# A change to a kernel

A Trainium2 kernel in Tile. Each change is traced through the code before it is run; then its result is given, and at the end why.

## The inputs

From the reference program:

~~~python
kernel_name = 'mk_conv_preact_d2_conv_nhwc768_00b6f5'
~~~

The reference program's inputs, by name, type and shape:

~~~text
x: float32 [4, 32, 32, 768]
L0_conv_Wq: float32 [768, 768]
L0_conv_bq: float32 [768]
L0_conv_Wk: float32 [768, 768]
L0_conv_bk: float32 [768]
L0_conv_Wv: float32 [768, 768]
L0_conv_bv: float32 [768]
L0_conv_Wp: float32 [768, 768]
L0_conv_bp: float32 [768]
L0_conv_rel_h: float32 [63, 64]
L0_conv_rel_w: float32 [63, 64]
L1_conv_w_qkv: float32 [2304, 768]
L1_conv_b_qkv: float32 [2304]
L1_conv_w_pool_q: float32 [3, 3, 1, 64]
L1_conv_w_pool_k: float32 [3, 3, 1, 64]
L1_conv_w_pool_v: float32 [3, 3, 1, 64]
L1_conv_g_q: float32 [64]
L1_conv_b_q: float32 [64]
L1_conv_g_k: float32 [64]
L1_conv_b_k: float32 [64]
L1_conv_g_v: float32 [64]
L1_conv_b_v: float32 [64]
L1_conv_rel_pos_h: float32 [127, 64]
L1_conv_rel_pos_w: float32 [127, 64]
L1_conv_w_proj: float32 [768, 768]
L1_conv_b_proj: float32 [768]
~~~

## The kernel

This version passes the check below.

~~~python
from contextlib import ExitStack
import numpy as np
import concourse.bass as bass
import concourse.tile as tile
from concourse import mybir
from concourse._compat import with_exitstack
F32 = mybir.dt.float32
AF = mybir.ActivationFunctionType
ALU = mybir.AluOpType
AX = mybir.AxisListType
PSUM = bass.MemoryType.PSUM
P = 128
B = 4
S = 32
T = S * S
C = 768
NC = C // P
D = 64
HALF = T // 2
QC = 512
NKT = T // P
SCALE = D**-0.5
EPS = 1e-5
BIAS = (0, 24)
TAPS = 48
LN = 75
NSMALL = 81
IDENT, GROUP, CENTRE, HEADS, ONES = 0, P, 2 * P, 3 * P, 3 * P + 2
NCONST = 3 * P + 2 + D
LIMIT = 1e15
@with_exitstack
def two_layers(ctx: ExitStack, tc: tile.TileContext, keep, x_in, wqkv, wproj, rels, blocks, vrow, small, const, onehot, out):
    nc = tc.nc
    pool = lambda name, bufs, **kw: ctx.enter_context(tc.tile_pool(name=name, bufs=bufs, **kw))
    fixed = pool("fixed", 1)
    dram = pool("dram", 1, space=bass.MemoryType.DRAM)
    xnp = pool("xnp", 2)
    wp = pool("wp", 2)
    work = pool("work", 2)
    one = pool("one", 1)
    stat = pool("stat", 3)
    ps_s = pool("ps_s", 2, space=PSUM)
    ps_av = pool("ps_av", 2, space=PSUM)
    ps_m = pool("ps_m", 2, space=PSUM)
    def bank(name):
        return ps_m.tile([P, 512], F32, tag="bank", name=name)
    def halves(ps, a, b, start=True, stop=True):
        for lo in (0, D):
            nc.tensor.matmul(ps[lo : lo + D], a[:, lo : lo + D], b, start=start, stop=stop)
    nc.scalar.preload_act_table_set("natural_log_exp_and_others")
    E = mybir.EngineType
    ctx.enter_context(tc.manual_schedule(engines={E.PE, E.DVE, E.Activation, E.Pool}))
    cst = fixed.tile([P, NCONST], F32, tag="cst", name="cst")
    nc.sync.dma_start(cst, const)
    ident = cst[:, IDENT : IDENT + P]
    sm = fixed.tile([P, NSMALL], F32, tag="sm", name="sm")
    nc.sync.dma_start(sm, small)
    def col(c, lo=0, hi=P):
        return sm[lo:hi, c : c + 1]
    def rsqrt(v, n, name):
        ln = stat.tile([P, n], F32, tag=f"ln{n}", name=f"ln_{name}")
        nc.scalar.activation(ln, v, AF.Ln)
        r = stat.tile([P, n], F32, tag=f"r{n}", name=f"r_{name}")
        nc.scalar.activation(r, ln, AF.Exp, scale=-0.5)
        t = stat.tile([P, n], F32, tag=f"t{n}", name=f"t_{name}")
        nc.vector.tensor_mul(t, r, r)
        nc.vector.tensor_mul(t, t, v)
        nc.vector.tensor_scalar(t, t, -0.5, 1.5, ALU.mult, ALU.add)
        nc.vector.tensor_mul(r, r, t)
        return r
    stages = [(b0 + k, layer) for b0 in range(0, B, 2) for layer in range(2) for k in range(2)]
    items = [(b, layer, hp) for b, layer in stages for hp in range(NC)]
    mid = [dram.tile([C, T], F32, tag=f"mid{b}", name=f"mid{b}") for b in range(B)]
    def rows(x):
        return x.rearrange("(p n) t -> p n t", n=NC)
    xns = {}
    weights = {}
    uses = [(i, s) for i in range(len(items)) for s in range(3)]
    uses.sort(key=lambda u: (u[0] - 1) * 16 + ((0, 5, 10), (-8, -5, 0))[items[u[0]][1]][u[1]])
    def load_xn(stage):
        b, layer = stage
        xn = xnp.tile([P, NC, T], F32, tag="xn", name="xn")
        src = rows(mid[b] if layer else x_in[b])
        for n in range(NC):
            nc.sync.dma_start(xn[:, n, :], src[:, n, :])
        xns[stage] = xn
    def load_weights(n):
        if n >= len(uses):
            return
        i, s = uses[n]
        _, layer, hp = items[i]
        if layer == 0 and s == 2:
            bv = wp.tile([P, P], F32, tag="bv", name="bv")
            nc.sync.dma_start(bv, vrow[:, hp * P : (hp + 1) * P].to_broadcast([P, P]))
            weights[i, "bv"] = bv
        w = wp.tile([P, NC, P], F32, tag="wqkv", name="wqkv_t", bufs=4)
        nc.sync.dma_start(w, wqkv[layer, hp, :, s])
        weights[i, s] = w
    def group_norm(stage):
        xn = xns[stage]
        st = stat.tile([P, NC * 2, 6], F32, tag="bn", name="bn", bufs=1)
        for n in range(NC):
            for h in range(2):
                nc.vector.bn_stats(st[:, 2 * n + h, :], xn[:, n, h * HALF : (h + 1) * HALF])
            if n in (1, 3):
                yield
        mv = stat.tile([P, 2], F32, tag="mv", name="mv")
        nc.vector.bn_aggr(mv, st.rearrange("p a b -> p (a b)"))
        yield
        group = cst[:, GROUP : GROUP + P]
        ps = bank("gn_mean")
        nc.tensor.matmul(ps[:, 0:1], group, mv[:, 0:1], start=True, stop=True)
        mean = stat.tile([P, 1], F32, tag="gmean", name="gmean")
        nc.vector.tensor_copy(mean, ps[:, 0:1])
        d = stat.tile([P, 1], F32, tag="gd", name="gd")
        nc.vector.tensor_sub(d, mv[:, 0:1], mean)
        nc.vector.scalar_tensor_tensor(d, d, d, mv[:, 1:2], ALU.mult, ALU.add)
        yield
        ps = bank("gn_var")
        nc.tensor.matmul(ps[:, 0:1], group, d, start=True, stop=True)
        v = stat.tile([P, 1], F32, tag="gv", name="gv")
        nc.vector.tensor_scalar(v, ps[:, 0:1], EPS, None, ALU.add)
        yield
        r = rsqrt(v, 1, "gn")
        yield
        for n in range(NC):
            nc.vector.tensor_scalar(xn[:, n, :], xn[:, n, :], mean, r, ALU.subtract, ALU.mult)
            if n % 2:
                yield
    load_xn(stages[0])
    sk = fixed.tile([P, NSMALL], F32, tag="sk", name="sk")
    nc.vector.tensor_scalar(sk, sm, SCALE, None, ALU.mult)
    pbias = fixed.tile([P, NC], F32, tag="pbias", name="pbias")
    kaugs, pads = [], []
    for i in range(2):
        kaug = fixed.tile([P, 2, T], F32, tag=f"kaug{i}", name=f"kaug{i}")
        for j in range(2):
            nc.sync.dma_start(kaug[D:P, j, :], onehot)
        kaugs.append(kaug)
        pad = fixed.tile([P, S + 2, S + 2], F32, tag=f"pad{i}", name=f"pad{i}")
        nc.gpsimd.memset(pad, 0.0)
        pads.append(pad)
    seen = fixed.tile([P, 2 * len(items) * (T // QC)], F32, tag="seen", name="seen")
    n_pads = [0]
    class Pair:
        def __init__(self, i):
            self.i = i
            self.b, self.layer, self.hp = items[i]
            self.y, self.pad, self.sq, self.c = {}, {}, {}, {}
            self.kaug = kaugs[i % 2]
        def load_table(self, g):
            self.rel = wp.tile([P, 2, S // 2, D], F32, tag="rel", name="rel", bufs=1)
            nc.sync.dma_start(self.rel, blocks[self.layer, :, :, g * (S // 2) : (g + 1) * (S // 2), :])
        def column(self, s):
            return BIAS[self.layer] + 6 * s + self.hp
        def product(self, s, h):
            xn, w = xns[self.b, self.layer], weights[self.i, s]
            ps = bank("qkv")
            for n in range(NC):
                halves(ps, w[:, n, :], xn[:, n, h * HALF : (h + 1) * HALF], n == 0, n == NC - 1)
            if h:
                load_weights(uses.index((self.i, s)) + 4)
            return ps
        def plain_v(self, h):
            if h == 0:
                self.vt = work.tile([P, NKT, P], F32, tag="vt", name="vt")
            xn, w = xns[self.b, self.layer], weights[self.i, 2]
            ps = bank("v")
            tiles = range(h * (NKT // 2), (h + 1) * (NKT // 2))
            for t, g in enumerate(tiles):
                for n in range(NC):
                    halves(
                        ps[:, t * P : (t + 1) * P], xn[:, n, g * P : (g + 1) * P], w[:, n, :], n == 0, n == NC - 1
                    )
            if h:
                load_weights(uses.index((self.i, 2)) + 4)
            nc.vector.tensor_tensor(
                self.vt[:, tiles.start : tiles.stop, :], ps.rearrange("p (a c) -> p a c", c=P),
                weights[self.i, "bv"].unsqueeze(1).to_broadcast([P, NKT // 2, P]), ALU.add,
            )
        def put_q(self, ps, h, scale, bias):
            cols = slice(h * HALF, (h + 1) * HALF)
            if h == 0:
                self.q = work.tile([P, T], F32, tag="q", name="q", bufs=NC + 2)
                self.qaug = work.tile([P, 2, T], F32, tag="qaug", name="qaug")
            nc.scalar.activation(self.q[:, cols], ps, AF.Identity, bias=bias, scale=scale)
            for j in range(2):
                nc.sync.dma_start(self.qaug[:D, j, cols], self.q[j * D : (j + 1) * D, cols])
        def put_k(self, ps, h, scale, bias):
            cols = slice(h * HALF, (h + 1) * HALF)
            for j in range(2):
                rows = slice(j * D, (j + 1) * D)
                part = lambda v: v if isinstance(v, float) else v[rows]
                nc.scalar.activation(
                    self.kaug[:D, j, cols], ps[rows, :], AF.Identity, bias=part(bias), scale=part(scale)
                )
        def plain(self, s, h):
            ps = self.product(s, h)
            c = self.column(s)
            if s == 0:
                self.put_q(ps, h, 1.0, col(c))
            else:
                self.put_k(ps, h, SCALE, sk[:, c : c + 1])
        def padded(self, s, h):
            if h == 0:
                self.pad[s] = pads[n_pads[0] % 2]
                n_pads[0] += 1
            ps = self.product(s, h)
            r = h * (S // 2) + 1
            nc.scalar.activation(
                self.pad[s][:, r : r + S // 2, 1 : S + 1], ps.rearrange("p (a b) -> p a b", b=S),
                AF.Identity, bias=col(self.column(s)),
            )
        def taps(self, s, lo, hi):
            if lo == 0:
                self.y[s] = work.tile([P, T], F32, tag="y", name="y")
            y3 = self.y[s].rearrange("p (a b) -> p a b", b=S)
            for t in range(lo, hi):
                window = self.pad[s][:, t // 3 : t // 3 + S, t % 3 : t % 3 + S]
                tap = col(TAPS + 9 * s + t)
                if t == 0:
                    nc.vector.tensor_scalar(y3, window, tap, None, ALU.mult)
                else:
                    nc.vector.scalar_tensor_tensor(y3, window, tap, y3, ALU.mult, ALU.add)
        def centre(self, s):
            y = self.y[s]
            self.c[s] = c = one.tile([P, T], F32, tag="c", name="c")
            self.sq[s] = sq = one.tile([P, T], F32, tag="sq", name="sq")
            for h in range(2):
                cols = slice(h * HALF, (h + 1) * HALF)
                ps = bank("ln_c")
                for t in range(NKT // 2):
                    g = h * (NKT // 2) + t
                    halves(ps[:, t * P : (t + 1) * P], y[:, g * P : (g + 1) * P], cst[:, CENTRE : CENTRE + P])
                nc.scalar.activation(sq[:, cols], ps, AF.Square)
                nc.scalar.copy(c[:, cols], ps)
        def squares(self, s):
            self.v = v = stat.tile([P, 2 * NKT], F32, tag="lnv", name="lnv")
            nc.vector.tensor_reduce(v, self.sq[s].rearrange("p (a d) -> p a d", d=D), AX.X, ALU.add)
            nc.vector.tensor_scalar(v, v, 1.0 / D, EPS, ALU.mult, ALU.add)
        def norm(self, s):
            r = rsqrt(self.v, 2 * NKT, "ln")
            c = self.c[s].rearrange("p (a d) -> p a d", d=D)
            dst = c
            if s == 2:
                self.vt = work.tile([P, NKT, P], F32, tag="vt", name="vt")
                dst = self.vt.rearrange("p t (j d) -> p (t j) d", d=D)
            nc.vector.tensor_tensor(dst, c, r.unsqueeze(2).to_broadcast([P, 2 * NKT, D]), ALU.mult)
        def back(self, s, h):
            ps = bank("ln_t")
            for t in range(NKT // 2):
                g = h * (NKT // 2) + t
                nc.tensor.transpose(ps[:, t * P : (t + 1) * P], self.c[s][:, g * P : (g + 1) * P], ident)
            g = LN + 2 * s
            if s == 0:
                self.put_q(ps, h, col(g), col(g + 1))
            else:
                self.put_k(ps, h, sk[:, g : g + 1], sk[:, g + 1 : g + 2])
        def positions(self, g):
            rel = self.rel
            ps = bank("rel")
            for k in range(S // 2):
                at = g * (S // 2) + k
                q = self.q.rearrange("p (a b) -> p a b", b=S)
                for i, of_line in enumerate((q[:, at, :], q[:, :, at])):
                    nc.tensor.matmul(
                        ps[i * D : (i + 1) * D, k * S : (k + 1) * S],
                        rel[:, i, k, :], of_line, start=True, stop=True,
                    )
            if g == 0:
                self.load_table(1)
            for j in range(2):
                lo = j * S
                nc.scalar.copy(self.qaug[D : D + S, j, g * HALF : (g + 1) * HALF], ps[lo : lo + S, :])
                by_col = self.qaug[D + S : P, j, :].rearrange("p (a b) -> p b a", b=S)
                nc.scalar.copy(
                    by_col[:, g * (S // 2) : (g + 1) * (S // 2), :],
                    ps[D + lo : D + lo + S, :].rearrange("p (b a) -> p b a", a=S),
                )
        def plan(self):
            Q, K, V = 0, 1, 2
            if not self.layer:
                return [
                    (0, lambda: (self.load_table(0), self.plain(Q, 0))),
                    (1, lambda: self.plain(Q, 1)),
                    (3, lambda: self.positions(0)),
                    (5, lambda: self.plain(K, 0)),
                    (6, lambda: self.plain(K, 1)),
                    (8, lambda: self.positions(1)),
                    (10, lambda: self.plain_v(0)),
                    (13, lambda: self.plain_v(1)),
                ]
            pieces = [
                (-8, lambda: self.padded(Q, 0)),
                (-7, lambda: self.padded(Q, 1)),
                (-5, lambda: self.padded(K, 0)),
                (-4, lambda: self.padded(K, 1)),
                (0, lambda: self.padded(V, 0)),
                (1, lambda: self.padded(V, 1)),
                (2, lambda: self.centre(Q)),
                (3, lambda: self.squares(Q)),
                (4, lambda: self.norm(Q)),
                (4, lambda: self.load_table(0)),
                (5, lambda: self.back(Q, 0)),
                (6, lambda: self.back(Q, 1)),
                (7, lambda: self.centre(K)),
                (8, lambda: self.squares(K)),
                (9, lambda: self.norm(K)),
                (10, lambda: self.positions(0)),
                (10, lambda: self.back(K, 0)),
                (11, lambda: self.back(K, 1)),
                (13, lambda: self.centre(V)),
                (13, lambda: self.positions(1)),
                (14, lambda: self.squares(V)),
                (15, lambda: self.norm(V)),
            ]
            taps = (
                (Q, -6, (1, 3, 3, 1, 1)),
                (K, -1, (1, 3, 3, 1, 1)),
                (V, 4, (1, 1, 1, 1, 3, 2)),
            )
            for s, r, counts in taps:
                lo = 0
                for n in counts:
                    pieces.append((r, lambda s=s, lo=lo, n=n: self.taps(s, lo, lo + n)))
                    r, lo = r + 1, lo + n
            return pieces
    late = []
    found = ()
    def attend(pair, os):
        qaug, kaug, vt, q = pair.qaug, pair.kaug, pair.vt, pair.q
        os.append(q)
        nonlocal found
        for c in range(T // QC):
            cols = slice(c * QC, (c + 1) * QC)
            av = ps_av.tile([P, QC], F32, tag="av", name="av")
            acc = work.tile([P, 2, QC], F32, tag="acc", name="acc", bufs=1)
            def weigh(kt, e, before, av=av, acc=acc, cols=cols):
                for j in range(2):
                    nc.tensor.matmul(
                        av[j * D : (j + 1) * D, :], vt[:, kt, j * D : (j + 1) * D], e[:, j, :],
                        start=(kt == 0), stop=(kt == NKT - 1),
                    )
                if kt == 1:
                    nc.vector.tensor_tensor(acc, before, e, ALU.add)
                elif kt:
                    nc.vector.tensor_tensor(acc, acc, e, ALU.add)
            def sums(acc=acc):
                z = bank("z")
                for j in range(2):
                    nc.tensor.matmul(
                        z[j * D : (j + 1) * D, :], cst[:, ONES : ONES + D], acc[:, j, :],
                        start=True, stop=True,
                    )
                t = work.tile([P, QC], F32, tag="t", name="t", bufs=1)
                nc.vector.tensor_scalar(t, z, 1e18, 1e-18, ALU.min, ALU.max)
                return z, t
            def inverse(z, t, c=c):
                at = 2 * (pair.i * (T // QC) + c)
                inv = work.tile([P, QC], F32, tag="inv", name="inv", bufs=1)
                nc.scalar.activation(inv, t, AF.Ln)
                nc.scalar.activation(inv, inv, AF.Exp, scale=-1.0, accum_out=seen[:, at : at + 1])
                nc.scalar.activation(z, t, AF.Copy, accum_out=seen[:, at + 1 : at + 2])
                return t, inv
            def result(t, inv, av=av, cols=cols):
                nc.vector.scalar_tensor_tensor(t, t, -1.0, inv, ALU.mult, ALU.mult)
                nc.vector.scalar_tensor_tensor(inv, t, 2.0, inv, ALU.add, ALU.mult)
                if pair.layer:
                    nc.vector.tensor_tensor(inv, av, inv, ALU.mult)
                    nc.vector.scalar_tensor_tensor(q[:, cols], inv, col(LN + 4), q[:, cols], ALU.mult, ALU.add)
                else:
                    nc.vector.tensor_tensor(q[:, cols], av, inv, ALU.mult)
            before = None
            for kt in range(NKT):
                ps = ps_s.tile([P, 2, QC], F32, tag="s", name="s")
                for j in range(2):
                    halves(ps[:, j, :], kaug[:, j, kt * P : (kt + 1) * P], qaug[:, j, cols])
                e = work.tile([P, 2, QC], F32, tag="e", name="e", bufs=4)
                nc.scalar.activation(e, ps, AF.Exp)
                if late:
                    late.pop(0)()
                late.insert(0, lambda kt=kt, e=e, before=before, weigh=weigh: weigh(kt, e, before))
                before = e
                yield
                if len(late) > 1:
                    found = late.pop(1)(*found)
                if kt == NKT - 1:
                    late.extend((sums, inverse, result))
                    found = ()
    def project(stage, os):
        b, layer = stage
        src, dst = rows(mid[b] if layer else x_in[b]), rows(out[b] if layer else mid[b])
        for m in range(NC):
            w = wp.tile([P, NC, P], F32, tag="wproj", name="wproj_t")
            nc.sync.dma_start(w, wproj[layer, :, :, m, :].rearrange("h p q -> p h q"))
            bias = col(BIAS[layer] + 18 + m)
            if layer:
                if b == 0:
                    ps = bank("pbias")
                    for n in range(NC):
                        nc.tensor.matmul(ps[:, 0:1], w[:, n, :], col(LN + 5), start=(n == 0), stop=(n == NC - 1))
                    nc.vector.tensor_tensor(pbias[:, m : m + 1], ps[:, 0:1], bias, ALU.add)
                bias = pbias[:, m : m + 1]
            for h in range(2):
                cols = slice(h * HALF, (h + 1) * HALF)
                x = wp.tile([P, HALF], F32, tag="x", name="x")
                nc.sync.dma_start(x, src[:, m, cols])
                ps = bank("proj")
                for n in range(NC):
                    halves(ps, w[:, n, :], os[n][:, cols], n == 0, n == NC - 1)
                nc.vector.scalar_tensor_tensor(x, ps, bias, x, ALU.add, ALU.add)
                nc.sync.dma_start(dst[:, m, cols], x)
                yield
    events = {}
    def at(step, piece):
        events.setdefault(step, []).append(piece)
    n_steps = NKT * (T // QC)
    oss = [[] for _ in stages]
    for k in range(1, len(stages)):
        first = (k - 1) * NC * n_steps
        at(first + n_steps, lambda k=k: load_xn(stages[k]))
        norm = group_norm(stages[k])
        for r in range(10):
            at(first + 2 * n_steps + 2 + 3 * r, lambda norm=norm: next(norm, None))
    pairs = [Pair(i) for i in range(len(items))]
    for i, pair in enumerate(pairs):
        for r, piece in pair.plan():
            at((i - 1) * n_steps + r, piece)
    for n in range(4):
        load_weights(n)
    for k, stage in enumerate(stages):
        steps = project(stage, oss[k])
        first = (k + 1) * NC * n_steps
        for r in range(2 * NC):
            at(first + 3 + r, lambda steps=steps: next(steps, None))
    for _ in group_norm(stages[0]):
        pass
    for step in sorted(e for e in events if e < 0):
        for piece in events.pop(step):
            piece()
    step = 0
    for i, pair in enumerate(pairs):
        for _ in attend(pair, oss[i // NC]):
            for piece in events.pop(step, ()):
                piece()
            step += 1
    late.pop(0)()
    for part in late:
        found = part(*found)
    for step in sorted(events):
        for piece in events.pop(step):
            piece()
    total = stat.tile([P, 1], F32, tag="total", name="total")
    nc.vector.tensor_reduce(total, seen, AX.X, ALU.add)
    good = stat.tile([P, 1], F32, tag="good", name="good")
    nc.vector.tensor_scalar(good, total, LIMIT, None, ALU.is_lt)
    ps = bank("good")
    nc.tensor.matmul(ps[:1, :1], cst[:, ONES : ONES + 1], good, start=True, stop=True)
    bad = keep.tile([1, 1], mybir.dt.int32, tag="bad", name="bad")
    nc.vector.tensor_scalar(bad, ps[:1, :1], -1.0, 1.0 * P, ALU.mult, ALU.add)
    return bad
@with_exitstack
def general(ctx: ExitStack, tc: tile.TileContext, bad, x_in, wqkv, wproj, rels, blocks, vrow, small, const, onehot, out):
    nc = tc.nc
    QS = 256
    n_bad = nc.values_load(bad, min_val=0, max_val=2 * P)
    ctx.enter_context(tc.If(n_bad > 0))
    pool = lambda name, bufs, **kw: ctx.enter_context(tc.tile_pool(name=name, bufs=bufs, **kw))
    work = pool("g_work", 1)
    ps_s = pool("g_ps_s", 1, space=PSUM)
    ps_m = pool("g_ps_m", 2, space=PSUM)
    def sb(shape, name):
        return work.tile(shape, F32, tag=name, name=f"g_{name}")
    def bank(name):
        return ps_m.tile([P, 512], F32, tag="bank", name=f"g_{name}")
    cst = sb([P, NCONST], "cst")
    nc.sync.dma_start(cst, const)
    ident = cst[:, IDENT : IDENT + P]
    sm = sb([P, NSMALL], "sm")
    nc.sync.dma_start(sm, small)
    rel = sb([D, 4, 2 * S - 1], "rel")
    nc.sync.dma_start(rel, rels.rearrange("t d r -> d t r"))
    kaug = sb([P, 2, T], "kaug")
    for j in range(2):
        nc.sync.dma_start(kaug[D:P, j, :], onehot)
    pad = sb([P, S + 2, S + 2], "pad")
    nc.gpsimd.memset(pad, 0.0)
    x = sb([P, NC, T], "x")
    xn = sb([P, NC, T], "xn")
    y = sb([P, T], "y")
    sq = sb([P, T], "sq")
    qaug = sb([P, 2, T], "qaug")
    vt = sb([P, NKT, P], "vt")
    e = sb([P, T], "e")
    pt = sb([P, 2, NKT, QS], "pt")
    o = sb([P, QS], "o")
    w = sb([P, 3, NC, P], "w")
    wo = sb([P, NC, P], "wo")
    bias3 = sb([P, 3], "bias3")
    def col(c, lo=0, hi=P):
        return sm[lo:hi, c : c + 1]
    def rsqrt(v, n):
        r, t = sb([P, n], f"r{n}"), sb([P, n], f"t{n}")
        nc.scalar.activation(r, v, AF.Ln)
        nc.scalar.activation(r, r, AF.Exp, scale=-0.5)
        nc.vector.tensor_mul(t, r, r)
        nc.vector.tensor_mul(t, t, v)
        nc.vector.tensor_scalar(t, t, -0.5, 1.5, ALU.mult, ALU.add)
        nc.vector.tensor_mul(r, r, t)
        return r
    def group_norm():
        st, mv = sb([P, NC * 2, 6], "bn"), sb([P, 2], "mv")
        for n in range(NC):
            for h in range(2):
                nc.vector.bn_stats(st[:, 2 * n + h, :], x[:, n, h * HALF : (h + 1) * HALF])
        nc.vector.bn_aggr(mv, st.rearrange("p a b -> p (a b)"))
        group = cst[:, GROUP : GROUP + P]
        ps = bank("mean")
        nc.tensor.matmul(ps[:, 0:1], group, mv[:, 0:1], start=True, stop=True)
        mean, d, v = sb([P, 1], "mean"), sb([P, 1], "d"), sb([P, 1], "v")
        nc.vector.tensor_copy(mean, ps[:, 0:1])
        nc.vector.tensor_sub(d, mv[:, 0:1], mean)
        nc.vector.scalar_tensor_tensor(d, d, d, mv[:, 1:2], ALU.mult, ALU.add)
        ps = bank("var")
        nc.tensor.matmul(ps[:, 0:1], group, d, start=True, stop=True)
        nc.vector.tensor_scalar(v, ps[:, 0:1], EPS, None, ALU.add)
        r = rsqrt(v, 1)
        for n in range(NC):
            nc.vector.tensor_scalar(xn[:, n, :], x[:, n, :], mean, r, ALU.subtract, ALU.mult)
    def layer_norm(s):
        for h in range(2):
            cols = slice(h * HALF, (h + 1) * HALF)
            ps = bank("ln_c")
            nc.tensor.matmul(ps, cst[:, CENTRE : CENTRE + P], y[:, cols], start=True, stop=True)
            nc.scalar.activation(sq[:, cols], ps, AF.Square)
            nc.scalar.activation(y[:, cols], ps, AF.Copy, scale=col(LN + 2 * s))
        ps = bank("ln_v")
        for t in range(NKT):
            nc.tensor.matmul(
                ps[:, 2 * t : 2 * t + 2], sq[:, t * P : (t + 1) * P], cst[:, HEADS : HEADS + 2],
                start=True, stop=True,
            )
        v = sb([P, 2 * NKT], "lnv")
        nc.vector.tensor_scalar(v, ps[:, : 2 * NKT], EPS, None, ALU.add)
        r = rsqrt(v, 2 * NKT)
        wide = sq.rearrange("p (a d) -> p a d", d=D)
        nc.vector.tensor_copy(wide, r.unsqueeze(2).to_broadcast([P, 2 * NKT, D]))
        for h in range(2):
            ps = bank("ln_r")
            for t in range(NKT // 2):
                g = h * (NKT // 2) + t
                nc.tensor.transpose(ps[:, t * P : (t + 1) * P], sq[:, g * P : (g + 1) * P], ident)
            cols = slice(h * HALF, (h + 1) * HALF)
            nc.vector.tensor_tensor(y[:, cols], y[:, cols], ps, ALU.mult)
        nc.vector.tensor_scalar(y, y, col(LN + 2 * s + 1), None, ALU.add)
    def prepare(layer):
        y3 = y.rearrange("p (a b) -> p a b", b=S)
        for s in (2, 0, 1):
            for h in range(2):
                cols = slice(h * HALF, (h + 1) * HALF)
                ps = bank("qkv")
                for n in range(NC):
                    nc.tensor.matmul(ps, w[:, s, n, :], xn[:, n, cols], start=(n == 0), stop=(n == NC - 1))
                r = h * (S // 2) + 1
                to = pad[:, r : r + S // 2, 1 : S + 1] if layer else y3[:, r - 1 : r - 1 + S // 2, :]
                nc.scalar.activation(
                    to, ps.rearrange("p (a b) -> p a b", b=S), AF.Identity, bias=bias3[:, s : s + 1]
                )
            if layer:
                for t in range(9):
                    window = pad[:, t // 3 : t // 3 + S, t % 3 : t % 3 + S]
                    tap = col(TAPS + 9 * s + t)
                    if t == 0:
                        nc.vector.tensor_scalar(y3, window, tap, None, ALU.mult)
                    else:
                        nc.vector.scalar_tensor_tensor(y3, window, tap, y3, ALU.mult, ALU.add)
                layer_norm(s)
            if s == 2:
                for t in range(NKT):
                    ps = bank("v_t")
                    nc.tensor.transpose(ps[:, :P], y[:, t * P : (t + 1) * P], ident)
                    nc.scalar.copy(vt[:, t, :], ps[:, :P])
            for j in range(2):
                lo, hi = j * D, (j + 1) * D
                if s == 0:
                    nc.vector.tensor_copy(qaug[:D, j, :], y[lo:hi, :])
                elif s == 1:
                    nc.vector.tensor_scalar(kaug[:D, j, :], y[lo:hi, :], SCALE, None, ALU.mult)
        q4 = qaug.rearrange("p j (a b) -> p j a b", b=S)
        by_row = q4.rearrange("p j a b -> p a j b")
        by_col = q4.rearrange("p j a b -> p b j a")
        for g in range(S // 8):
            ps = bank("rel")
            for k in range(8):
                at = 8 * g + k
                lo, hi = S - 1 - at, 2 * S - 1 - at
                nc.tensor.matmul(
                    ps[D : D + S, k * 2 * S : (k + 1) * 2 * S],
                    rel[:, 2 * layer, lo:hi], q4[:D, :, at, :], start=True, stop=True,
                )
                nc.tensor.matmul(
                    ps[D + S : P, k * 2 * S : (k + 1) * 2 * S],
                    rel[:, 2 * layer + 1, lo:hi], q4[:D, :, :, at], start=True, stop=True,
                )
            split = ps.rearrange("p (k j c) -> p k j c", k=8, j=2)
            nc.scalar.copy(by_row[D : D + S, 8 * g : 8 * g + 8], split[D : D + S])
            nc.vector.tensor_copy(by_col[D + S : P, 8 * g : 8 * g + 8], split[D + S : P])
    def attend(layer):
        for c in range(T // QS):
            cols = slice(c * QS, (c + 1) * QS)
            for j in range(2):
                for t in range(QS // P):
                    q0 = c * QS + t * P
                    ps = ps_s.tile([P, 2, 512], F32, tag="s", name="g_s")
                    for h in range(2):
                        nc.tensor.matmul(
                            ps[:, h, :], qaug[:, j, q0 : q0 + P], kaug[:, j, h * HALF : (h + 1) * HALF],
                            start=True, stop=True,
                        )
                    flat = ps.rearrange("p a b -> p (a b)")
                    top, total, inv = sb([P, 1], "top"), sb([P, 1], "total"), sb([P, 1], "inv")
                    nc.vector.tensor_reduce(top, flat, AX.X, ALU.max, negate=True)
                    nc.scalar.activation(e, flat, AF.Exp, bias=top, accum_out=total)
                    nc.vector.reciprocal(inv, total)
                    nc.vector.tensor_scalar(e, e, inv, None, ALU.mult)
                    for kt in range(NKT):
                        tp = bank("tp")
                        nc.tensor.transpose(tp[:, :P], e[:, kt * P : (kt + 1) * P], ident)
                        nc.scalar.copy(pt[:, j, kt, t * P : (t + 1) * P], tp[:, :P])
            av = bank("av")
            for kt in range(NKT):
                for j in range(2):
                    nc.tensor.matmul(
                        av[j * D : (j + 1) * D, :QS], vt[:, kt, j * D : (j + 1) * D], pt[:, j, kt, :],
                        start=(kt == 0), stop=(kt == NKT - 1),
                    )
            if layer:
                for j in range(2):
                    lo, hi = j * D, (j + 1) * D
                    nc.vector.tensor_tensor(o[lo:hi, :], av[lo:hi, :QS], qaug[:D, j, cols], ALU.add)
            else:
                nc.vector.tensor_copy(o, av[:, :QS])
            for m in range(NC):
                ps = bank("proj")
                nc.tensor.matmul(ps[:, :QS], wo[:, m, :], o, start=True, stop=True)
                nc.vector.tensor_tensor(x[:, m, cols], ps[:, :QS], x[:, m, cols], ALU.add)
    with tc.For_i(0, B) as b:
        nc.sync.dma_start(x, x_in[b].rearrange("(p n) t -> p n t", n=NC))
        for layer in range(2):
            group_norm()
            for m in range(NC):
                nc.vector.tensor_scalar(x[:, m, :], x[:, m, :], col(BIAS[layer] + 18 + m), None, ALU.add)
            with tc.For_i(0, NC) as hp:
                nc.sync.dma_start(w, wqkv[layer, hp])
                nc.sync.dma_start(wo, wproj[layer, hp])
                by_pair = small[:, BIAS[layer] : BIAS[layer] + 18].rearrange("p (s h) -> p h s", h=NC)
                nc.sync.dma_start(bias3, by_pair[:, hp, :])
                prepare(layer)
                attend(layer)
        nc.sync.dma_start(out[b].rearrange("(p n) t -> p n t", n=NC), x)
def _laid_out(inp):
    f = {k: np.asarray(v) for k, v in inp.items()}
    x = np.ascontiguousarray(f["x"].reshape(B, T, C).transpose(0, 2, 1))
    w0 = np.stack([f[f"L0_conv_W{k}"].reshape(P, NC, NC, P) for k in "qkv"])
    w0 = w0.transpose(3, 1, 0, 2, 4)
    w1 = f["L1_conv_w_qkv"].reshape(3, NC, P, P, NC).transpose(1, 3, 0, 4, 2)
    p0 = f["L0_conv_Wp"].reshape(NC, P, P, NC).transpose(0, 1, 3, 2)
    p1 = f["L1_conv_w_proj"].reshape(P, NC, NC, P).transpose(2, 3, 1, 0)
    n = 2 * S - 1
    names = ("L0_conv_rel_h", "L0_conv_rel_w", "L1_conv_rel_pos_h", "L1_conv_rel_pos_w")
    rels = np.stack([f[k][:n][::-1].T for k in names])
    blocks = np.zeros((2, 2, D, 2, S, 2, S), np.float32)
    for at in range(S):
        window = rels[:, :, S - 1 - at : n - at].reshape(2, 2, D, S).transpose(0, 2, 1, 3)
        for j in range(2):
            blocks[:, j, :, :, at, j] = window
    cols = [f[f"L0_conv_b{k}"].reshape(NC, P).T for k in "qkv"]
    cols += [f["L0_conv_bp"].reshape(P, NC)]
    cols += [f["L1_conv_b_qkv"].reshape(3 * NC, P).T, f["L1_conv_b_proj"].reshape(P, NC)]
    cols += [np.tile(f[f"L1_conv_w_pool_{k}"].reshape(9, D).T, (2, 1)) for k in "qkv"]
    for k in "qkv":
        cols += [np.tile(f[f"L1_conv_{v}_{k}"].reshape(D, 1), (2, 1)) for v in "gb"]
    eye = np.eye(P, dtype=np.float32)
    head = np.kron(np.eye(2), np.full((D, D), 1.0 / D))
    const = np.zeros((P, NCONST), np.float32)
    const[:, IDENT : IDENT + P] = eye
    const[:, GROUP : GROUP + P] = np.kron(np.eye(P // 4), np.full((4, 4), 0.25))
    const[:, CENTRE : CENTRE + P] = eye - head
    const[:, HEADS : HEADS + 2] = np.kron(np.eye(2), np.full((D, 1), 1.0 / D))
    const[:, ONES : ONES + D] = 1.0
    key = np.arange(T)
    onehot = np.concatenate([np.arange(S)[:, None] == key // S, np.arange(S)[:, None] == key % S])
    return {
        "x": x,
        "wqkv": np.ascontiguousarray(np.stack([w0, w1])),
        "wproj": np.ascontiguousarray(np.stack([p0, p1])),
        "rels": np.ascontiguousarray(rels),
        "blocks": blocks.reshape(2, P, 2, S, D),
        "vrow": np.ascontiguousarray(f["L0_conv_bv"].reshape(1, C)),
        "small": np.ascontiguousarray(np.concatenate(cols, axis=1)),
        "const": const,
        "onehot": onehot.astype(np.float32),
    }
def kernel(**inputs):
    import concourse.bacc as bacc
    from concourse.bass_utils import run_bass_kernel_spmd
    nc = bacc.Bacc("TRN2", target_bir_lowering=False, num_devices=1)
    arrays = {f"in_{k}": v for k, v in _laid_out(inputs).items()}
    args = [nc.dram_tensor(k, v.shape, mybir.dt.from_np(v.dtype), kind="ExternalInput").ap() for k, v in arrays.items()]
    out = nc.dram_tensor("out_0", (B, C, T), F32, kind="ExternalOutput").ap()
    with tile.TileContext(nc) as tc, tc.tile_pool(name="keep", bufs=1) as keep:
        bad = two_layers(tc, keep, *args, out)
        general(tc, bad, *args, out)
    r = run_bass_kernel_spmd(nc, [arrays], core_ids=[0])
    got = r.results[0]["out_0"]
    return np.ascontiguousarray(got.transpose(0, 2, 1)).reshape(B, S, S, C)
~~~

## The check

Each version is built for the chip and then run in the instruction-level simulator with its race detector on. The run must end, and the outputs must be finite and agree with the reference within bounds. A version can fail by a data race, a semaphore race, a deadlock, NaN or inf, wrong values, a read of memory that it has not written, or a refusal by the build. The simulator fills memory that was never written with NaN and refuses most reads of bytes that still belong to an earlier tile. Tile gives a tile its slot at its first write; tiles of one tag take their slots in the order in which the code first writes them, while other ready work may be reordered; a deadlock over slots is found when the kernel is built.

## Change 1, to the kernel above

~~~diff
--- before.py
+++ after.py
@@ -5,6 +5,8 @@
 from concourse import mybir
 from concourse._compat import with_exitstack
 F32 = mybir.dt.float32
+F32R = mybir.dt.float32r
+I32 = mybir.dt.int32
 AF = mybir.ActivationFunctionType
 ALU = mybir.AluOpType
 AX = mybir.AxisListType
@@ -76,7 +78,7 @@
     xns = {}
     weights = {}
     uses = [(i, s) for i in range(len(items)) for s in range(3)]
-    uses.sort(key=lambda u: (u[0] - 1) * 16 + ((0, 5, 10), (-8, -5, 0))[items[u[0]][1]][u[1]])
+    uses.sort(key=lambda u: (u[0] - 1) * 16 + ((0, 5, 11), (-8, -4, 2))[items[u[0]][1]][u[1]])
     def load_xn(stage):
         b, layer = stage
         xn = xnp.tile([P, NC, T], F32, tag="xn", name="xn")
@@ -93,7 +95,7 @@
             bv = wp.tile([P, P], F32, tag="bv", name="bv")
             nc.sync.dma_start(bv, vrow[:, hp * P : (hp + 1) * P].to_broadcast([P, P]))
             weights[i, "bv"] = bv
-        w = wp.tile([P, NC, P], F32, tag="wqkv", name="wqkv_t", bufs=4)
+        w = wp.tile([P, NC, P], F32, tag="wqkv", name="wqkv_t", bufs=3)
         nc.sync.dma_start(w, wqkv[layer, hp, :, s])
         weights[i, s] = w
     def group_norm(stage):
@@ -131,12 +133,13 @@
     sk = fixed.tile([P, NSMALL], F32, tag="sk", name="sk")
     nc.vector.tensor_scalar(sk, sm, SCALE, None, ALU.mult)
     pbias = fixed.tile([P, NC], F32, tag="pbias", name="pbias")
-    kaugs, pads = [], []
+    ones = fixed.tile([P, T], F32R, tag="ones", name="ones")
+    plain = one.tile([P, T], F32, tag="whole", name="plain")
+    for j in range(2):
+        nc.sync.dma_start(plain[j * D : (j + 1) * D, :], onehot)
+    nc.scalar.copy(ones, plain)
+    pads = []
     for i in range(2):
-        kaug = fixed.tile([P, 2, T], F32, tag=f"kaug{i}", name=f"kaug{i}")
-        for j in range(2):
-            nc.sync.dma_start(kaug[D:P, j, :], onehot)
-        kaugs.append(kaug)
         pad = fixed.tile([P, S + 2, S + 2], F32, tag=f"pad{i}", name=f"pad{i}")
         nc.gpsimd.memset(pad, 0.0)
         pads.append(pad)
@@ -147,7 +150,6 @@
             self.i = i
             self.b, self.layer, self.hp = items[i]
             self.y, self.pad, self.sq, self.c = {}, {}, {}, {}
-            self.kaug = kaugs[i % 2]
         def load_table(self, g):
             self.rel = wp.tile([P, 2, S // 2, D], F32, tag="rel", name="rel", bufs=1)
             nc.sync.dma_start(self.rel, blocks[self.layer, :, :, g * (S // 2) : (g + 1) * (S // 2), :])
@@ -159,7 +161,7 @@
             for n in range(NC):
                 halves(ps, w[:, n, :], xn[:, n, h * HALF : (h + 1) * HALF], n == 0, n == NC - 1)
             if h:
-                load_weights(uses.index((self.i, s)) + 4)
+                load_weights(uses.index((self.i, s)) + 3)
             return ps
         def plain_v(self, h):
             if h == 0:
@@ -173,7 +175,7 @@
                         ps[:, t * P : (t + 1) * P], xn[:, n, g * P : (g + 1) * P], w[:, n, :], n == 0, n == NC - 1
                     )
             if h:
-                load_weights(uses.index((self.i, 2)) + 4)
+                load_weights(uses.index((self.i, 2)) + 3)
             nc.vector.tensor_tensor(
                 self.vt[:, tiles.start : tiles.stop, :], ps.rearrange("p (a c) -> p a c", c=P),
                 weights[self.i, "bv"].unsqueeze(1).to_broadcast([P, NKT // 2, P]), ALU.add,
@@ -182,18 +184,11 @@
             cols = slice(h * HALF, (h + 1) * HALF)
             if h == 0:
                 self.q = work.tile([P, T], F32, tag="q", name="q", bufs=NC + 2)
-                self.qaug = work.tile([P, 2, T], F32, tag="qaug", name="qaug")
             nc.scalar.activation(self.q[:, cols], ps, AF.Identity, bias=bias, scale=scale)
-            for j in range(2):
-                nc.sync.dma_start(self.qaug[:D, j, cols], self.q[j * D : (j + 1) * D, cols])
         def put_k(self, ps, h, scale, bias):
-            cols = slice(h * HALF, (h + 1) * HALF)
-            for j in range(2):
-                rows = slice(j * D, (j + 1) * D)
-                part = lambda v: v if isinstance(v, float) else v[rows]
-                nc.scalar.activation(
-                    self.kaug[:D, j, cols], ps[rows, :], AF.Identity, bias=part(bias), scale=part(scale)
-                )
+            if h == 0:
+                self.k = work.tile([P, T], F32, tag="k", name="k")
+            nc.scalar.activation(self.k[:, h * HALF : (h + 1) * HALF], ps, AF.Identity, bias=bias, scale=scale)
         def plain(self, s, h):
             ps = self.product(s, h)
             c = self.column(s)
@@ -224,7 +219,7 @@
                     nc.vector.scalar_tensor_tensor(y3, window, tap, y3, ALU.mult, ALU.add)
         def centre(self, s):
             y = self.y[s]
-            self.c[s] = c = one.tile([P, T], F32, tag="c", name="c")
+            self.c[s] = c = work.tile([P, T], F32, tag="c", name="c")
             self.sq[s] = sq = one.tile([P, T], F32, tag="sq", name="sq")
             for h in range(2):
                 cols = slice(h * HALF, (h + 1) * HALF)
@@ -258,6 +253,9 @@
                 self.put_k(ps, h, sk[:, g : g + 1], sk[:, g + 1 : g + 2])
         def positions(self, g):
             rel = self.rel
+            if g == 0:
+                self.whole = one.tile([P, T], F32, tag="whole", name="whole")
+            bias = self.whole
             ps = bank("rel")
             for k in range(S // 2):
                 at = g * (S // 2) + k
@@ -270,54 +268,65 @@
             if g == 0:
                 self.load_table(1)
             for j in range(2):
-                lo = j * S
-                nc.scalar.copy(self.qaug[D : D + S, j, g * HALF : (g + 1) * HALF], ps[lo : lo + S, :])
-                by_col = self.qaug[D + S : P, j, :].rearrange("p (a b) -> p b a", b=S)
+                lo, at = j * S, j * D
+                nc.scalar.copy(bias[at : at + S, g * HALF : (g + 1) * HALF], ps[lo : lo + S, :])
+                by_col = bias[at + S : at + D, :].rearrange("p (a b) -> p b a", b=S)
                 nc.scalar.copy(
                     by_col[:, g * (S // 2) : (g + 1) * (S // 2), :],
                     ps[D + lo : D + lo + S, :].rearrange("p (b a) -> p b a", a=S),
                 )
+        def split(self):
+            self.bias = work.tile([P, 2, T], F32R, tag="bias", name="bias")
+            for h in range(2):
+                cols = slice(h * HALF, (h + 1) * HALF)
+                whole = self.whole[:, cols]
+                high = work.tile([P, HALF], F32, tag="t", name="high", bufs=1)
+                nc.vector.tensor_scalar(high.bitcast(I32), whole.bitcast(I32), -(1 << 12), None, ALU.bitwise_and)
+                nc.scalar.copy(self.bias[:, 0, cols], high)
+                nc.vector.tensor_tensor(self.bias[:, 1, cols], whole, high, ALU.subtract)
         def plan(self):
             Q, K, V = 0, 1, 2
             if not self.layer:
                 return [
                     (0, lambda: (self.load_table(0), self.plain(Q, 0))),
-                    (1, lambda: self.plain(Q, 1)),
-                    (3, lambda: self.positions(0)),
+                    (2, lambda: self.plain(Q, 1)),
+                    (4, lambda: self.positions(0)),
                     (5, lambda: self.plain(K, 0)),
-                    (6, lambda: self.plain(K, 1)),
+                    (7, lambda: self.plain(K, 1)),
                     (8, lambda: self.positions(1)),
-                    (10, lambda: self.plain_v(0)),
+                    (10, lambda: self.split()),
+                    (11, lambda: self.plain_v(0)),
                     (13, lambda: self.plain_v(1)),
                 ]
             pieces = [
                 (-8, lambda: self.padded(Q, 0)),
-                (-7, lambda: self.padded(Q, 1)),
-                (-5, lambda: self.padded(K, 0)),
-                (-4, lambda: self.padded(K, 1)),
-                (0, lambda: self.padded(V, 0)),
-                (1, lambda: self.padded(V, 1)),
-                (2, lambda: self.centre(Q)),
-                (3, lambda: self.squares(Q)),
-                (4, lambda: self.norm(Q)),
-                (4, lambda: self.load_table(0)),
-                (5, lambda: self.back(Q, 0)),
-                (6, lambda: self.back(Q, 1)),
-                (7, lambda: self.centre(K)),
-                (8, lambda: self.squares(K)),
-                (9, lambda: self.norm(K)),
+                (-6, lambda: self.padded(Q, 1)),
+                (-4, lambda: self.padded(K, 0)),
+                (-2, lambda: self.padded(K, 1)),
+                (2, lambda: self.padded(V, 0)),
+                (4, lambda: self.padded(V, 1)),
+                (3, lambda: self.centre(Q)),
+                (5, lambda: self.squares(Q)),
+                (7, lambda: self.norm(Q)),
+                (7, lambda: self.load_table(0)),
+                (8, lambda: self.back(Q, 0)),
+                (8, lambda: self.back(Q, 1)),
+                (9, lambda: self.centre(K)),
                 (10, lambda: self.positions(0)),
-                (10, lambda: self.back(K, 0)),
-                (11, lambda: self.back(K, 1)),
+                (11, lambda: self.squares(K)),
+                (12, lambda: self.positions(1)),
+                (13, lambda: self.norm(K)),
                 (13, lambda: self.centre(V)),
-                (13, lambda: self.positions(1)),
-                (14, lambda: self.squares(V)),
-                (15, lambda: self.norm(V)),
+                (14, lambda: self.back(K, 0)),
+                (14, lambda: self.back(K, 1)),
+                (14, lambda: self.split()),
+                (15, lambda: self.squares(V)),
+                (16, lambda: self.norm(V)),
             ]
             taps = (
-                (Q, -6, (1, 3, 3, 1, 1)),
-                (K, -1, (1, 3, 3, 1, 1)),
-                (V, 4, (1, 1, 1, 1, 3, 2)),
+                (Q, -4, (2, 2, 2, 2, 1)),
+                (K, 2, (2, 2, 2, 2, 1)),
+                (V, 8, (2, 2, 3, 2)),
             )
             for s, r, counts in taps:
                 lo = 0
@@ -326,11 +335,12 @@
                     r, lo = r + 1, lo + n
             return pieces
     late = []
-    found = ()
+    rest, found = [], ()
     def attend(pair, os):
-        qaug, kaug, vt, q = pair.qaug, pair.kaug, pair.vt, pair.q
+        q, k, bias = pair.q, pair.k, pair.bias
         os.append(q)
-        nonlocal found
+        nonlocal late, found
+        new = []
         for c in range(T // QC):
             cols = slice(c * QC, (c + 1) * QC)
             av = ps_av.tile([P, QC], F32, tag="av", name="av")
@@ -338,7 +348,7 @@
             def weigh(kt, e, before, av=av, acc=acc, cols=cols):
                 for j in range(2):
                     nc.tensor.matmul(
-                        av[j * D : (j + 1) * D, :], vt[:, kt, j * D : (j + 1) * D], e[:, j, :],
+                        av[j * D : (j + 1) * D, :], pair.vt[:, kt, j * D : (j + 1) * D], e[:, j, :],
                         start=(kt == 0), stop=(kt == NKT - 1),
                     )
                 if kt == 1:
@@ -372,20 +382,31 @@
                     nc.vector.tensor_tensor(q[:, cols], av, inv, ALU.mult)
             before = None
             for kt in range(NKT):
+                keys = slice(kt * P, (kt + 1) * P)
                 ps = ps_s.tile([P, 2, QC], F32, tag="s", name="s")
-                for j in range(2):
-                    halves(ps[:, j, :], kaug[:, j, kt * P : (kt + 1) * P], qaug[:, j, cols])
+                heads = [slice(j * D, (j + 1) * D) for j in range(2)]
+                for j, rows in enumerate(heads):
+                    nc.tensor.matmul(ps[:, j, :], k[rows, keys], q[rows, cols], start=True, stop=False)
+                for part in range(2):
+                    for j, rows in enumerate(heads):
+                        nc.tensor.matmul(
+                            ps[:, j, :], ones[rows, keys], bias[rows, part, cols], start=False, stop=part == 1
+                        )
                 e = work.tile([P, 2, QC], F32, tag="e", name="e", bufs=4)
                 nc.scalar.activation(e, ps, AF.Exp)
-                if late:
-                    late.pop(0)()
-                late.insert(0, lambda kt=kt, e=e, before=before, weigh=weigh: weigh(kt, e, before))
+                new.append(lambda kt=kt, e=e, before=before, weigh=weigh: weigh(kt, e, before))
                 before = e
+                if kt % 2 == 0:
+                    continue
+                for weighing in late:
+                    weighing()
+                late, new = new, []
                 yield
-                if len(late) > 1:
-                    found = late.pop(1)(*found)
+                yield
+                if rest:
+                    found = rest.pop(0)(*found)
                 if kt == NKT - 1:
-                    late.extend((sums, inverse, result))
+                    rest.extend((sums, inverse, result))
                     found = ()
     def project(stage, os):
         b, layer = stage
@@ -426,7 +447,7 @@
     for i, pair in enumerate(pairs):
         for r, piece in pair.plan():
             at((i - 1) * n_steps + r, piece)
-    for n in range(4):
+    for n in range(3):
         load_weights(n)
     for k, stage in enumerate(stages):
         steps = project(stage, oss[k])
@@ -444,8 +465,9 @@
             for piece in events.pop(step, ()):
                 piece()
             step += 1
-    late.pop(0)()
-    for part in late:
+    for weighing in late:
+        weighing()
+    for part in rest:
         found = part(*found)
     for step in sorted(events):
         for piece in events.pop(step):
~~~

### Trace

1. The diff, hunk by hunk.
 - Names `F32R` and `I32` are added.
 - The `uses` sort keys become (0,5,11) and (-8,-4,2). Tag `wqkv` goes from 4 to 3 buffers, with prefetch distance 3.
 - `kaug` is dropped. `ones` [P,T] F32R comes in, filled from `plain` (tag `whole`, pool `one`).
 - `put_q` loses `qaug`. `put_k` writes `self.k` (tag `k`, 2 buffers). Tag `c` moves to `work` (2 buffers).
 - `positions` writes `self.whole`. The new `split` writes `bias` [P,2,T] F32R and a scratch `high` in tag `t`, `bufs=1`.
 - The plan steps and tap counts are moved.
 - `attend` is regrouped in pairs of kt, with lists `late`, `new` and `rest`. Scores are now K=64 matmuls into `ps[:, j, :]`.
 - The start loads 3 weights, and the final flush uses `late` and `rest`.

2. SBUF space, since growth is large, in bytes per partition rounded to 32.
 - fixed: 1824+352+352+32+4096+9280+768 = 16704.
 - xnp: 49152.
 - wp: bv 1024, wqkv 9216, rel 8192, wproj 6144, x 4096 = 28672.
 - work: vt 8192, q 32768, k 8192, y 8192, c 8192, acc 4096, t 2048, inv 2048, e 16384, bias 16384 = 106496.
 - one: 8192. stat: 1920. keep: 32.
 - The sum is 211168. The Trainium skill's SBUF page gives about 208 KiB usable. It fits with about 1,700 to spare.
 - PSUM is 4+2+2 = 8 banks, unchanged.

3. Weights with 3 slots. Does each load come after the last read of its slot and before its use?
 - Layer 0 to 1, pairs 11 and 12: the keys are 160, 165, 168, 171, 172, 178. The second halves run at 162, 167, 170, 173, 174, 180, in the same order.
 - The K weight of pair 12 (172) is loaded at 167. The V weight of pair 12 (178) is loaded at 170.
 - Steady layer 1 is -8, -4, 2, then 8, with second halves at -6, -2, 4. Closed by `load_weights(uses.index((self.i, s)) + 3)`.

4. Pads, y, c and sq in layer 1.
 - Q's pad is written at -8 and -6 and read by taps at -4..0. V reuses it at 2 and 4.
 - K's pad is read at 2..6, and the next Q writes it at 8. V's taps end at 11, and the next K writes at 12.
 - y: Q's centre at 3 precedes V's first tap at 8. K's centre at 9 precedes the next Q tap at 12.
 - c: `back(Q)` at 8 precedes `centre(V)` at 13. `back(K)` at 14 precedes the next `centre(Q)` at 19.
 - sq: squares at 5, 11 and 15 each precede the next centre at 9, 13 and 19. All close.

5. Score matmuls.
 - Row tile 0:64 writes bank j=0 and row tile 64:128 writes bank j=1, so two row tiles never share a bank.
 - Each bank has its own `start=True` before its two accumulating parts.
 - `ones` and `bias` are written as F32R by ScalarE and VectorE, and both matmul operands there are F32R. Mixing F32 and F32R matmuls in one group is not ruled out; the Trainium skill does not say more.
 - `high` keeps 11 fraction bits and the remainder goes in part 1, so the value is well preserved.
 - The bias rows agree with `onehot`: at..at+S row, at+S..at+D column. No fault here.

6. `pair.vt`. Layer 1 writes it in `norm(V)` at r=16, the pair's own first yield. The weighings for kt 0 and 1 are traced in `for weighing in late` at kt=3, after it, and `pair.vt` is read late. Closed.

7. Timing of `rest`.
 - In the running pair, steps are counted from its start S. An odd kt makes two yields, then one pop.
 - c=0: kt=1 yields steps 0,1; kt=3 yields 2,3; kt=5 yields 4,5; kt=7 yields 6,7. Then `rest.extend((sums, inverse, result))`.
 - c=1: kt=1 yields 8,9, then `sums`. kt=3 yields 10,11, then `inverse`. kt=5 yields 12,13, then `result`.
 - For c=1 of the previous pair, the pops come after steps 1, 3 and 5.

8. Tag `t`, one slot. Can `split` fall inside the life of the `t` made in `sums`?
 - `sums` writes it: `nc.vector.tensor_scalar(t, z, 1e18, 1e-18, ALU.min, ALU.max)`, traced after step 9.
 - `inverse` reads it on ScalarE after step 11. `result` reads and rewrites it on VectorE after step 13.
 - In layer 0 `(10, lambda: self.split())` for pair 1 lies at step (1-1)*16+10 = 10, while pair 0 runs c=1.
 - So VectorE's order in the code is: `sums` writes `t`; `split` writes `high` (same tag, `bufs=1`) twice over; then `result` uses `t`.
 - `high` gets its slot at its first write, only once `t` is released. `t` is released after all its accessors, the last being `result`.
 - Could `result` go ahead of `split`? `tc.manual_schedule(engines={E.PE, E.DVE, E.Activation, E.Pool})` names DVE, so its instructions are taken to keep code order. `result` stands behind the `high` write on that queue. That is a cycle: `high` waits for `result`, and `result` waits for `high`.
 - The prologue `split` of pair 0 at -6 has no live `t`, and layer 1's `split` at 14 follows `result` at 13. The cycle needs only layer 0, and pair 1 already meets it.

9. `project` against the moved `result`.
 - For stage k, `first` is S, and its generator is advanced at S+3, S+4 and so on.
 - At S+4 it runs m=0, h=1, reading `os[5][:, 512:1024]`.
 - The last pair's c=1 `result`, `nc.vector.tensor_tensor(q[:, cols], av, inv, ALU.mult)`, is now traced after S+5. In the passing code the three parts were popped after S, S+1 and S+2.
 - The matmul is therefore ordered before the write and takes the raw q in place of attention output. That would be wrong values in channels with n=0 for the second half of T, in every stage but the last, which is flushed first.

10. The remaining places.
 - k has two slots, the next pair's being written at 5 or 14 while pair i runs. bias has two slots as well.
 - `whole` is read by `split` before the next `positions(0)`.
 - `load_table(0)` at 7 follows `positions(1)` of the earlier pair. xn loads at +16 follow the last projection write at +14.
 - No further fault appears.

11. Weighing. Two faults stand. The slot cycle on tag `t` (step 8) does not depend on data and would be met when the kernel is built, before any value is computed. The early projection read (step 9) would show as wrong values only if the build came through. The forecast is a deadlock over the single `t` slot between `split` and `result` on VectorE.

Verdict before the run: it deadlocks (chance of passing: 3 in 100).

### Result

The version deadlocked.

~~~text
DeadlockException: Deadlock detected!
Tile x_3498 (needed by I-3499, InstDMACopy from kernel.py::428) is waiting for a slot of tag 'x' (without tag= or offset=, a tile's tag is its name) of pool 'wp' (bufs=2); all of that tag's slots are held by x_3379, x_3464.
Tile wproj_t_3575 (needed by I-3576, InstDMACopy from kernel.py::416) is waiting for a slot of tag 'wproj' of pool 'wp' (bufs=2); all of that tag's slots are held by wproj_t_3377, wproj_t_3496.
Tile bv_1325 (needed by I-1326, InstDMACopy from kernel.py::96) is waiting for a slot of tag 'bv' (without tag= or offset=, a tile's tag is its name) of pool 'wp' (bufs=2); all of that tag's slots are held by bv_417, bv_845.
Tile wqkv_t_847 (needed by I-848, InstDMACopy from kernel.py::99) is waiting for a slot of tag 'wqkv' of pool 'wp' (bufs=3); all of that tag's slots are held by wqkv_t_419, wqkv_t_495, wqkv_t_614.
Tile high_709 (needed by I-710, InstTensorScalarPtr from kernel.py::284) is waiting for a slot of tag 't' of pool 'work' (bufs=1); all of that tag's slots are held by t_683.
Tile rel_1033 (needed by I-1034, InstDMACopy from kernel.py::155) is waiting for a slot of tag 'rel' (without tag= or offset=, a tile's tag is its name) of pool 'wp' (bufs=1); all of that tag's slots are held by rel_910.
Tile v_796 (needed by I-797, InstMatmult from kernel.py::51) is waiting for a slot of tag 'bank' of pool 'ps_m' (bufs=2); all of that tag's slots are held by v_718, z_680.
If the tiles on a line above must be live at the same time, raise bufs= for their tag or give some of them another tag.
  line 733, in kernel: with tile.TileContext(nc) as tc, tc.tile_pool(name="keep", bufs=1) as keep:
~~~

## Trying a fix

Step 8 found it: high_709, needed by I-710 from split, waits for tag 't' (bufs=1), held by t_683. Layer 0's split must move past result; a separate tag needs 2048 bytes against about 1,700 spare. Step 9's early projection read is mended too.

~~~diff
--- before.py
+++ after.py
@@ -295,5 +295,5 @@
                     (7, lambda: self.plain(K, 1)),
                     (8, lambda: self.positions(1)),
-                    (10, lambda: self.split()),
+                    (14, lambda: self.split()),
                     (11, lambda: self.plain_v(0)),
                     (13, lambda: self.plain_v(1)),
@@ -454,5 +454,5 @@
         first = (k + 1) * NC * n_steps
         for r in range(2 * NC):
-            at(first + 3 + r, lambda steps=steps: next(steps, None))
+            at(first + 6 + 5 * r // 6, lambda steps=steps: next(steps, None))
     for _ in group_norm(stages[0]):
         pass
~~~

At 14 `split` follows `result` of step 13 and still precedes the pair's scores at 16. Projection pieces now span S+6 to S+15: after the last `result` at S+5, before `load_xn` at S+16 and before the ninth `q` tile, which comes at S+16 at the earliest, so its eight slots suffice. No space is added. The remaining risk is a value or build fault in the mixed F32 and F32R score groups, which the deadlock hid. Chance of passing: 83 in 100.

The patched version passed the check.

The run confirms that both hunks together pass in the simulator (not run on a chip); neither was tested alone, so the projection hunk is not proven. The patch cures the slot cycle for the check. It gives up the early `split` and starts the projection three steps later. The cause's "must move past result" is too strong: steps 6 to 9 also hold no live `t`, and step 8 behind `positions(1)`, or step 9, would have `whole` complete for `split`; no run tried either. No other printed place needs mending.

## Why change 1 failed

With the engines in code order, a one-slot tile must see its last accessor before the next tile of its tag is first written on that accessor's engine; this rests on the notes on slots and on the code's order. Before the change only `sums` made tiles of tag `t`. The second rule: a projection piece must be traced after the `result` that writes the columns it reads. The passing code popped all three parts by S+2, ahead of its first piece at S+3.

On a chip. The build stops while the instructions are being ordered, so no program exists and nothing reaches a chip.

The trace in hindsight. The forecast was right. Step 8 decided it, with the right tiles, steps and pair. The space sum of 211168 bytes recounts.
Step 8 took the code order on DVE from the name `tc.manual_schedule`; the deadlock bears that out as likely.
Step 9's second fault recounts too: `project` with m=0, h=1 is traced at S+4, and `result` only after S+5. No run shows its wrong values. The patched version does not have it, since `at(first + 6 + 5 * r // 6` starts at S+6 and ends at S+15.
The pass of the patched version settles, for the simulator only, step 5's doubt about F32 and F32R matmuls in one group.

To carry over. When a piece of an interleaved schedule borrows a one-buffer tag, place its step number against the first write and last use of the other tile of that tag in every plan, for each layer, with the engines in code order. When a deferred step such as `result` moves later, recheck its consumers' start steps.
